# A change to a kernel

A Trainium2 kernel in Tile. Each change is traced through the code before it is run; then its result is given, and at the end why.

## The inputs

From the reference program:

~~~python
kernel_name = 'mk_xattn_seq_d1_seqx_r4_088bf2'
_drawn_inputs = setup_inputs
def setup_inputs(seed: int=0):
    np.random.seed(seed)
    _w = jnp.asarray
    def _rec_inputs():
        import jax
        import jax.numpy as jnp
        _rk = jax.random.key(seed)
        x = -0.000719 + 1.001 * jax.random.normal(jax.random.fold_in(_rk, 1), (8, 112, 320), jnp.float32)
        _lenS = 112 - jax.random.randint(jax.random.fold_in(_rk, 7), (8,), 0, max(1, 112 // 4) + 1, jnp.int32)
        _lenS2 = 375 - jax.random.randint(jax.random.fold_in(_rk, 8), (8,), 0, max(1, 375 // 4) + 1, jnp.int32)
        _ctx_2048P = jax.random.normal(jax.random.fold_in(_rk, 11), (8, 16, 512), jnp.float32)
        _ctx_2048c = jax.random.dirichlet(jax.random.fold_in(_rk, 511), 0.3 * jnp.ones((16,), jnp.float32), (8, 375))
        _ctx_2048t = jnp.einsum('bsk,bkd->bsd', _ctx_2048c, _ctx_2048P)
        _ctx_2048t = _ctx_2048t * jax.lax.rsqrt(jnp.mean(jnp.square(_ctx_2048t)) + 1e-12) * 0.953939
        ctx_2048 = 0.00257118 + 0.99863 * (_ctx_2048t + 0.3 * jax.random.normal(jax.random.fold_in(_rk, 611), (8, 375, 512), jnp.float32))
        fside_S_0 = jax.random.uniform(jax.random.fold_in(_rk, 12), (112,), jnp.float32, 0.0, 0.999706)
        return (x, ctx_2048, fside_S_0)
    x, ctx_2048, fside_S_0 = _rec_inputs()
    def _L0_xattn_setup():
        import jax, jax.numpy as jnp
        import numpy as np
        HEADS = 20
        NUM_TOKENS = 4
        IP_SCALE = 1.0
        SEM_SCALE = 0.5
        RESCALE = 1.0
        EPS = 1e-12
        def _l2norm(x, axis=-1):
            n = jnp.sqrt(jnp.sum(x * x, axis=axis, keepdims=True))
            return x / jnp.maximum(n, EPS)
        key = jax.random.key(seed)
        ks = jax.random.split(key, 10)
        B, S, C = (2, 256, 320)
        T, E = (81, 512)
        inp = {'hidden_states': jax.random.normal(ks[0], (B, S, C), jnp.float32), 'encoder_hidden_states': jax.random.normal(ks[1], (B, T, E), jnp.float32), 'spatial_mask': jax.random.uniform(ks[2], (S,), jnp.float32), 'W_q': jax.random.normal(ks[3], (C, C), jnp.float32) * C ** (-0.5), 'W_k': jax.random.normal(ks[4], (E, C), jnp.float32) * E ** (-0.5), 'W_v': jax.random.normal(ks[5], (E, C), jnp.float32) * E ** (-0.5), 'W_k_ip': jax.random.normal(ks[6], (E, C), jnp.float32) * E ** (-0.5), 'W_v_ip': jax.random.normal(ks[7], (E, C), jnp.float32) * E ** (-0.5), 'W_out': jax.random.normal(ks[8], (C, C), jnp.float32) * C ** (-0.5), 'b_out': jnp.zeros((C,), jnp.float32)}
        return inp
    _L0_xattn_all = _L0_xattn_setup()
    _L0_xattn_in = {k: v for k, v in _L0_xattn_all.items() if k in ('W_q', 'W_k', 'W_v', 'W_k_ip', 'W_v_ip', 'W_out', 'b_out')}
    del _L0_xattn_all
    return {'x': x, 'ctx_2048': ctx_2048, 'fside_S_0': fside_S_0, 'L0_xattn_W_q': _L0_xattn_in['W_q'], 'L0_xattn_W_k': _L0_xattn_in['W_k'], 'L0_xattn_W_v': _L0_xattn_in['W_v'], 'L0_xattn_W_k_ip': _L0_xattn_in['W_k_ip'], 'L0_xattn_W_v_ip': _L0_xattn_in['W_v_ip'], 'L0_xattn_W_out': _L0_xattn_in['W_out'], 'L0_xattn_b_out': _L0_xattn_in['b_out']}
def setup_inputs(seed=0):
    import zlib
    import numpy as np
    out = dict(_drawn_inputs(seed))
    spreads = {'L0_xattn_b_out': (0.0, 0.1)}
    factors = {}
    for name, (base, spread) in spreads.items():
        noise = np.random.default_rng([zlib.crc32(name.encode()), seed]).standard_normal(out[name].shape)
        drawn = base * np.exp(spread * noise) if base else spread * noise
        out[name] = jnp.asarray(drawn.astype(out[name].dtype))
    for name, factor in factors.items():
        out[name] = (out[name] * factor).astype(out[name].dtype)
    return out
~~~

## The kernel

This version passes the check below.

~~~python
from contextlib import ExitStack
import concourse.bass as bass
import concourse.tile as tile
from concourse import mybir
from concourse.masks import make_identity
from concourse._compat import with_exitstack
F32 = mybir.dt.float32
AF = mybir.ActivationFunctionType
ALU = mybir.AluOpType
AX = mybir.AxisListType
HEADS = 20
NIP = 4
SEM_SCALE = 0.5
EPS = 1e-12
@with_exitstack
def kernel_body(
    ctx: ExitStack,
    tc: tile.TileContext,
    x: bass.AP,
    ehs: bass.AP,
    smask: bass.AP,
    w_q: bass.AP,
    w_k: bass.AP,
    w_v: bass.AP,
    w_k_ip: bass.AP,
    w_v_ip: bass.AP,
    w_out: bass.AP,
    b_out: bass.AP,
    out: bass.AP,
):
    nc = tc.nc
    P = 128
    B, S, C = x.shape
    T, E = ehs.shape[1:]
    H = HEADS
    D = C // H
    TT = T - NIP
    NT = (T + P - 1) // P
    TP = NT * P
    NE = E // P
    HC = P // D
    NC = (C + P - 1) // P
    CP = NC * P
    FULL = C // P
    REST = C - FULL * P
    RG = 32
    HN = H * NIP
    KH = (TT + 1) // 2
    VW = NIP + 1 + D
    UW = TT + VW
    UV = UW - D
    SCALE = D ** -0.5
    N = B * NIP
    LEAD = 2
    GROUP = 4
    NG = H // GROUP
    BLK = TP // RG
    QN = P // RG
    WC = [UW - c * P for c in range(NT)]
    GCOL = [sum(WC[:c]) for c in range(NT + 1)]
    GW = GCOL[NT]
    UCOL = QN * GW
    assert (H, D, NC, NT, P) == (20, 16, 3, 3, 128) and RG == 2 * D
    DEAL = ((0, 1, 2, 3), (3, 2, 1, 0), (0, 1, 2, 3))
    def dealt(b, c):
        return DEAL[c] if b > 0 else DEAL[0]
    groups = [[i * HC + 2 * a + r for a in range(GROUP)] for i in range(2) for r in range(2)]
    groups.append([2 * HC + 2 * (a % 2) + a // 2 for a in range(GROUP)])
    const = ctx.enter_context(tc.tile_pool(name="const", bufs=1))
    io = ctx.enter_context(tc.tile_pool(name="io", bufs=2))
    work = ctx.enter_context(tc.tile_pool(name="work", bufs=2))
    small = ctx.enter_context(tc.tile_pool(name="small", bufs=3))
    dram = ctx.enter_context(tc.tile_pool(name="dram", bufs=2, space=bass.MemoryType.DRAM))
    ps_qd = ctx.enter_context(tc.tile_pool(name="ps_qd", bufs=4, space=bass.MemoryType.PSUM))
    ps_sc = ctx.enter_context(tc.tile_pool(name="ps_sc", bufs=2, space=bass.MemoryType.PSUM))
    ps_mm = ctx.enter_context(tc.tile_pool(name="ps_mm", bufs=2, space=bass.MemoryType.PSUM))
    turn = []
    pools = {"mm": ps_mm, "sc": ps_sc, "qd": ps_qd}
    def bank(name, spare=False):
        tag = turn.pop(0) if turn else "sc" if spare else "mm"
        return pools[tag].tile([P, 512], F32, tag=tag, name=name)
    engines = {mybir.EngineType.PE, mybir.EngineType.SP, mybir.EngineType.DVE}
    ctx.enter_context(tc.manual_schedule(engines=engines))
    prologue = ctx.enter_context(ExitStack())
    prologue.enter_context(tc.manual_schedule())
    x_sb = const.tile([S, B, C], F32, tag="x_sb", name="x_sb")
    wq_sb = const.tile([P, NC, CP], F32, tag="wq_sb", name="wq_sb")
    wk_sb = const.tile([P, NE, C], F32, tag="wk_sb", name="wk_sb")
    wv_sb = const.tile([P, NE, C], F32, tag="wv_sb", name="wv_sb")
    wip = work.tile([P, UCOL], F32, tag="u", name="wip")
    wkip_sb = wip[:, : NE * C].rearrange("p (e f) -> p e f", f=C)
    wvip_sb = wip[:, NE * C : 2 * NE * C].rearrange("p (e f) -> p e f", f=C)
    wo_sb = const.tile([P, NC, C], F32, tag="wo_sb", name="wo_sb")
    ip_sb = const.tile([N, E], F32, tag="ip_sb", name="ip_sb")
    sm_sb = const.tile([S, 1], F32, tag="sm_sb", name="sm_sb")
    bias_sb = const.tile([S, C], F32, tag="bias_sb", name="bias_sb")
    def load_channels(eng, t, w):
        eng.dma_start(t[:, :FULL, :C], w[: FULL * P, :].rearrange("(i p) f -> p i f", p=P))
        eng.dma_start(t[:REST, FULL, :C], w[FULL * P :, :])
    def load_embed(eng, t, w):
        eng.dma_start(t[:, :, :C], w.rearrange("(p e) f -> p e f", e=NE))
    def chunk(t, e):
        return t.rearrange("t (p e) -> t e p", e=NE)[:, e, :]
    def load_ctx(b):
        ct = io.tile([P, NT, E], F32, tag="ct", name=f"ct_{b}")
        if b > 0:
            v = ct.rearrange("p c e -> p (c e)").rearrange("p (j f) -> p j f", f=P)
            full = TT // RG
            nc.gpsimd.memset(v[:, full, :], 0.0)
            for a in range(QN):
                nc.sync.dma_start(
                    v[a * RG : (a + 1) * RG, :full, :],
                    ehs[b, : full * RG, a * P : (a + 1) * P].rearrange("(j i) f -> i j f", i=RG),
                )
            for a in range(QN):
                nc.sync.dma_start(
                    v[a * RG : a * RG + TT - full * RG, full, :],
                    ehs[b, full * RG : TT, a * P : (a + 1) * P],
                )
            return v
        for c in range(NT):
            rows = min(P, T - c * P)
            some = rows - rows % 16
            nc.sync.dma_start(ct[:some, c, :], ehs[b, c * P : c * P + some, :])
            if some < rows:
                nc.sync.dma_start(ct[some:rows, c, :], ehs[b, c * P + some : c * P + rows, :])
        return ct
    loaded = {0: load_ctx(0)}
    nc.scalar.dma_start(ip_sb, ehs[:, TT:, :])
    wv_in = work.tile([P, BLK, P], F32, tag="xgT", name="wv_in")
    wv_in = wv_in.rearrange("p j k -> p (j k)")[:, : NE * C].rearrange("p (e f) -> p e f", f=C)
    load_embed(nc.sync, wv_in, w_v)
    nc.sync.dma_start(x_sb[:, 0, :], x[0])
    load_channels(nc.sync, wq_sb, w_q)
    load_embed(nc.sync, wk_sb, w_k)
    loaded[1] = load_ctx(1)
    ident = const.tile([P, P], F32, tag="ident", name="ident")
    make_identity(nc, ident)
    nc.gpsimd.memset(wq_sb[REST:, FULL, :], 0.0)
    half = const.tile([P, 2, P], F32, tag="half", name="half")
    def halves(c):
        nc.gpsimd.memset(half[:, c, :], 1.0)
        for p, q in enumerate(DEAL[c]):
            nc.gpsimd.memset(half[p * RG : (p + 1) * RG, c, q * RG : (q + 1) * RG], 0.5)
    halves(0)
    hmask = const.tile([P, HC], F32, tag="hmask", name="hmask")
    nc.vector.tensor_reduce(
        hmask, ident.rearrange("p (h d) -> p h d", d=D), AX.X, ALU.add
    )
    nc.vector.tensor_scalar_mul(hmask, hmask, SCALE)
    emask = const.tile([P, 2], F32, tag="emask", name="emask")
    nc.vector.tensor_reduce(
        emask, hmask.rearrange("p (g r) -> p r g", r=2), AX.X, ALU.add
    )
    ug = const.tile([P, GCOL[NT]], F32, tag="ug", name="ug")
    for c in range(NT):
        nc.gpsimd.memset(ug[:, GCOL[c + 1] - D - 1 : GCOL[c + 1] - D], 1.0)
        nc.gpsimd.memset(ug[:, GCOL[c + 1] - D : GCOL[c + 1]], 0.0)
    NX = 2
    x_ring = []
    for i in range(NX):
        xt = const.tile([P, QN, TP], F32, tag=f"xg_{i}", name=f"xg_{i}")
        nc.gpsimd.memset(xt, 0.0)
        x_ring.append(xt)
    attn_ring = []
    for i in range(2):
        attn_ring.append(const.tile([S, CP], F32, tag=f"attn_{i}", name=f"attn_{i}"))
    def more_constants():
        halves(1)
        nc.gpsimd.memset(wo_sb[REST:, FULL, :], 0.0)
        for at in attn_ring:
            nc.gpsimd.memset(at[:, C:], 0.0)
    ipT = const.tile([P, NE, N], F32, tag="ipT", name="ipT")
    ipnT = const.tile([P, NE, N], F32, tag="ipnT", name="ipnT")
    kip = const.tile([P, NC, N], F32, tag="kip", name="kip")
    kipb = const.tile([P, NC, HC, NIP], F32, tag="kipb", name="kipb")
    vipd = dram.tile([N, C], F32, tag="vipd", name="vipd", bufs=1)
    vipx = dram.tile([H, NIP, C], F32, tag="vipx", name="vipx", bufs=1)
    def order_values():
        wv_by = wv_sb[:, :, :C].rearrange("p e (a g d) -> p e a g d", g=NG, d=D)
        for i in range(FULL):
            nc.vector.tensor_copy(
                wv_by[:, :, :, 2 * i : 2 * i + 2, :],
                wv_in[:, :, i * P : (i + 1) * P].rearrange("p e (a r d) -> p e a r d", r=2, d=D),
            )
        last = wv_in[:, :, FULL * P :].rearrange("p e (u v d) -> p e u v d", v=2, d=D)
        for v in range(2):
            nc.vector.tensor_copy(wv_by[:, :, 2 * v : 2 * v + 2, 2 * FULL, :], last[:, :, :, v, :])
    parts = [slice(n * C // 2, (n + 1) * C // 2) for n in range(2)]
    def normalised_prompts():
        sq = work.tile([N, E], F32, tag="ipn", name="ipsq", bufs=1)
        ss = small.tile([N, 1], F32, tag="ipss", name="ipss", bufs=1)
        nc.vector.tensor_tensor_reduce(
            out=sq, in0=ip_sb, in1=ip_sb, scale=1.0, scalar=0.0, op0=ALU.mult, op1=ALU.add,
            accum_out=ss,
        )
        nc.vector.tensor_scalar_max(ss, ss, EPS * EPS)
        rn = small.tile([N, 1], F32, tag="iprn", name="iprn", bufs=1)
        nc.scalar.activation(rn, ss, AF.Sqrt)
        nc.vector.reciprocal(rn, rn)
        ipn = work.tile([N, E], F32, tag="ipn", name="ipn", bufs=1)
        nc.vector.tensor_scalar(ipn, ip_sb, rn, 0.5, op0=ALU.mult, op1=ALU.mult)
        yield
        for src, dst, n in ((ipn, ipnT, "n"), (ip_sb, ipT, "r")):
            ps = bank(f"ps_ipT{n}")
            for e in range(NE):
                nc.tensor.transpose(
                    ps[:, e * N : (e + 1) * N], chunk(src, e), ident[:N, :N]
                )
            nc.vector.tensor_copy(
                dst, ps[:, : NE * N].rearrange("p (e n) -> p e n", n=N)
            )
        yield
    def prompt_projections():
        ps = bank("ps_kv")
        for e in range(NE):
            for i, w in enumerate((wkip_sb, wvip_sb)):
                for n, part in enumerate(parts):
                    m = 2 * i + n
                    nc.tensor.matmul(
                        ps[m * N : (m + 1) * N, : C // 2],
                        ipT[:, e, :],
                        w[:, e, part],
                        start=(e == 0),
                        stop=(e == NE - 1),
                    )
        kv = work.tile([P, CP], F32, tag="vip", name="kv", bufs=1)
        nc.scalar.copy(kv[:N, parts[0]], ps[:N, : C // 2])
        nc.scalar.copy(kv[:N, parts[1]], ps[N : 2 * N, : C // 2])
        nc.scalar.copy(kv[2 * N :, : C // 2], ps[2 * N :, : C // 2])
        nc.gpsimd.tensor_copy(kv[:N, C:], kv[:N, FULL * P : C])
        yield
        ps = bank("ps_kipT")
        for i in range(NC):
            nc.tensor.transpose(
                ps[:, i * N : (i + 1) * N], kv[:N, i * P : (i + 1) * P], ident[:N, :N]
            )
        nc.scalar.copy(kip, ps[:, : NC * N].rearrange("p (i n) -> p i n", n=N))
        for i in range(NC):
            nc.vector.tensor_tensor(
                kipb[:, i],
                kip[:, i, :NIP].unsqueeze(1).to_broadcast([P, HC, NIP]),
                hmask.unsqueeze(2).to_broadcast([P, HC, NIP]),
                ALU.mult,
            )
        yield
        for n, part in enumerate(parts):
            m = 2 + n
            nc.sync.dma_start(vipd[:, part], kv[m * N : (m + 1) * N, : C // 2])
        yield
    def load_inputs(b0, b1):
        nc.gpsimd.dma_start(x_sb[:, b0:b1, :], x[b0:b1].rearrange("b s c -> s b c"))
    queries = {}
    pairs = [[0]] + [list(range(b, min(b + 2, B))) for b in range(1, B, 2)]
    def project_queries(bs):
        n = len(bs)
        xT = work.tile([P, NC, 2 * S], F32, tag="xT", name=f"xT_{bs[0]}", bufs=1)
        qm = work.tile([P, NC, 2, 2 * S], F32, tag="qm", name=f"qm_{bs[0]}", bufs=2)
        qT = const.tile([P, NC, S], F32, tag="qT", name="qT") if bs[0] == 0 else None
        for j, b in enumerate(bs):
            queries[b] = (qT, qm, j)
        nc.gpsimd.memset(xT[REST:, FULL, :], 0.0)
        for i in range(NC):
            cn = min(P, C - i * P)
            if bs[0] == 0:
                ps = ps_qd.tile([P, 512], F32, tag="qd", name=f"ps_x_0_{i}")
            else:
                ps = bank(f"ps_x_{bs[0]}_{i}", spare=bs[0] > 1 and i > 0)
            for j, b in enumerate(bs):
                nc.tensor.transpose(
                    ps[:cn, j * S : (j + 1) * S], x_sb[:, b, i * P : i * P + cn], ident[:S, :S]
                )
            nc.scalar.copy(xT[:cn, i, : n * S], ps[:cn, : n * S])
            yield
        for i in range(NC):
            ps = bank(f"ps_q_{bs[0]}_{i}")
            for j in range(NC):
                nc.tensor.matmul(
                    ps[:, : n * S],
                    wq_sb[:, j, i * P : (i + 1) * P],
                    xT[:, j, : n * S],
                    start=(j == 0),
                    stop=(j == NC - 1),
                )
            for r in range(2):
                nc.vector.tensor_scalar_mul(
                    qm[:, i, r, : n * S], ps[:, : n * S], emask[:, r : r + 1]
                )
            if qT is not None:
                nc.scalar.copy(qT[:, i, :], ps[:, :S])
            yield
    st = {}
    def load_next(b):
        if 2 <= b < B:
            loaded[b] = load_ctx(b)
    def begin(b):
        s = st[b] = dict(ct=loaded.pop(b))
        s["ctxT"] = work.tile([P, NE, TP], F32, tag="ctxT", name=f"ctxT_{b}")
        if b == 0:
            nc.gpsimd.memset(s["ctxT"][:, :, T:], 0.0)
        s["kT"] = work.tile([P, NC, T], F32, tag="kT", name=f"kT_{b}")
        s["vd"] = dram.tile([TP, C], F32, tag="vd", name=f"vd_{b}")
        s["u"] = work.tile([P, UCOL], F32, tag="u", name=f"u_{b}")
        s["vr"] = work.tile([P, BLK, NG, D], F32, tag="vr", name=f"vr_{b}")
        s["ipl"] = work.tile([S, H, NIP], F32, tag="ipl", name=f"ipl_{b}")
        s["ss"] = work.tile([S, H], F32, tag="ss", name=f"ss_{b}")
        s["pvs"] = work.tile([S, H, VW], F32, tag="pvs", name=f"pvs_{b}")
        s["vip"] = work.tile([S, NIP, H, D], F32, tag="vipb", name=f"vip_{b}")
    def region(b, c):
        u = st[b]["u"].rearrange("p (q w) -> p q w", w=GW)
        return u[:, :, GCOL[c] : GCOL[c + 1]]
    def prompts_behind(b):
        nc.gpsimd.tensor_copy(
            st[b]["ctxT"][:, :, TT:T], ipnT[:, :, b * NIP : (b + 1) * NIP]
        )
    def transposed_context(b):
        begin(b)
        s = st[b]
        ct, ctxT = s["ct"], s["ctxT"]
        if b > 0:
            for c in range(NT):
                some = slice(c * QN, (c + 1) * QN)
                nc.vector.transpose(
                    ctxT[:, :, c * P : (c + 1) * P].rearrange("p e (j i) -> p j e i", i=RG),
                    ct[:, some, :].rearrange("p j (k e) -> p j e k", e=NE),
                )
                if c == NT - 1:
                    prompts_behind(b)
                yield
            return
        for c in range(NT):
            rows = min(P, TT - c * P)
            ps = bank(f"ps_c_{b}_{c}")
            for e in range(NE):
                nc.tensor.transpose(
                    ps[:, e * P : e * P + rows],
                    chunk(ct[:, c, :], e)[:rows],
                    ident[:rows, :rows],
                )
            o = ctxT[:, :, c * P : c * P + rows]
            i = ps.rearrange("p (e t) -> p e t", t=P)[:, :, :rows]
            if c % 2:
                nc.vector.tensor_copy(o, i)
            else:
                nc.scalar.copy(o, i)
            yield
    def awake(n, end=False):
        ps = bank(f"ps_w_{n}", spare=not end)
        for _ in range(n):
            nc.tensor.matmul(ps[:, :P], ident, ident, start=True, stop=True)
    def first_gram():
        ctxT = st[0]["ctxT"]
        banks = []
        for c in range(NT):
            banks.append(ps_qd.tile([P, 512], F32, tag="qd", name=f"ps_g_0_{c}"))
            if c == NT - 1:
                nc.gpsimd.tensor_copy(ctxT[:, :, TT:T], ipnT[:, :, :NIP])
            c0, c1 = c * P, min(c * P + P, T)
            for r in range(c + 1):
                for e in range(NE):
                    nc.tensor.matmul(
                        banks[r][:, c0 - r * P : c1 - r * P],
                        ctxT[:, e, r * P : (r + 1) * P],
                        ctxT[:, e, c0:c1],
                        start=(e == 0),
                        stop=(e == NE - 1),
                    )
                if c == NT - 1:
                    doubled(banks[r], r, 0)
                yield
    def doubled(ps, c, h):
        t0 = c * P
        k = min(P, TT - t0)
        g = ug[:, GCOL[c] : GCOL[c] + T - t0]
        nc.scalar.mul(g, ps[:, : T - t0], 2.0)
        nc.gpsimd.tensor_tensor(g[:, :k], g[:, :k], half[:, h, :k], ALU.mult)
    def gram(b):
        ctxT = st[b]["ctxT"]
        for c in range(NT):
            t0 = c * P
            ps = bank(f"ps_g_{b}_{c}")
            for e in range(NE):
                for p, q in enumerate(DEAL[c]):
                    s0 = q * RG if e > 0 else 0
                    nc.tensor.matmul(
                        ps[p * RG : (p + 1) * RG, s0 : T - t0],
                        ctxT[:, e, t0 + q * RG : t0 + (q + 1) * RG],
                        ctxT[:, e, t0 + s0 : T],
                        start=(e == 0),
                        stop=(e == NE - 1),
                    )
            doubled(ps, c, c % 2)
            yield
    def gram_to_groups(b, blocks):
        for q in blocks:
            for a in range(GROUP):
                nc.sync.dma_start(
                    st[b]["u"][a * RG : (a + 1) * RG, q * GW : (q + 1) * GW],
                    ug[q * RG : (q + 1) * RG, :],
                )
    def keys(b):
        s = st[b]
        if b > 0:
            nc.gpsimd.tensor_copy(s["kT"][:, :, TT:], kip[:, :, b * NIP : (b + 1) * NIP])
        for i in range(FULL):
            ps = bank(f"ps_k_{b}_{i}")
            for e in range(NE):
                nc.tensor.matmul(
                    ps[:, :TT],
                    wk_sb[:, e, i * P : (i + 1) * P],
                    s["ctxT"][:, e, :TT],
                    start=(e == 0),
                    stop=(e == NE - 1),
                )
            nc.scalar.copy(s["kT"][:, i, :TT], ps[:, :TT])
            yield
        last_keys(b, bank(f"ps_k_{b}_{FULL}", spare=0 < b < B - 1))
        yield
    def last_keys(b, ps):
        s = st[b]
        for e in range(NE):
            for n in range(2):
                nc.tensor.matmul(
                    ps[n * REST : (n + 1) * REST, : min((n + 1) * KH, TT) - n * KH],
                    wk_sb[:, e, FULL * P :],
                    s["ctxT"][:, e, n * KH : min((n + 1) * KH, TT)],
                    start=(e == 0),
                    stop=(e == NE - 1),
                )
        for n in range(2):
            t = slice(n * KH, min((n + 1) * KH, TT))
            for m in range(2):
                nc.scalar.copy(
                    s["kT"][m * REST : (m + 1) * REST, FULL, t],
                    ps[n * REST : (n + 1) * REST, : t.stop - t.start],
                )
    def values(b):
        s = st[b]
        s["vext"] = work.tile([P, NT, C], F32, tag="vext", name=f"vext_{b}", bufs=1)
        ctxT, vext = s["ctxT"], s["vext"]
        for c in range(NT):
            ps = bank(f"ps_v_{b}_{c}")
            for e in range(NE):
                nc.tensor.matmul(
                    ps[:, :C],
                    ctxT[:, e, c * P : (c + 1) * P],
                    wv_sb[:, e, :],
                    start=(e == 0),
                    stop=(e == NE - 1),
                )
            nc.scalar.copy(vext[:, c, :], ps[:, :C])
            yield
    def values_to_dram(b, eng, c0=0, c1=NT):
        s = st[b]
        if b == 0:
            eng.dma_start(
                s["vd"][c0 * P : c1 * P].rearrange("(c p) x -> p c x", p=P),
                s["vext"][:, c0:c1, :C],
            )
            return
        for c in range(c0, c1):
            q = 0
            while q < QN:
                p, n = DEAL[c].index(q), 1
                while q + n < QN and p + n < QN and DEAL[c][p + n] == q + n:
                    n += 1
                to = c * P + p * RG
                eng.dma_start(
                    s["vd"][to : to + n * RG], s["vext"][q * RG : (q + n) * RG, c, :C]
                )
                q += n
    def values_to_groups(b, c0=0, c1=NT):
        s = st[b]
        w = NG * D
        for a in range(GROUP):
            nc.sync.dma_start(
                s["vr"][a * RG : (a + 1) * RG, c0 * QN : c1 * QN].rearrange(
                    "p j g d -> p j (g d)"
                ),
                s["vd"][c0 * P : c1 * P, a * w : (a + 1) * w].rearrange("(j i) x -> i j x", i=RG),
            )
    def prompt_values(b):
        nc.sync.dma_start(
            st[b]["vip"].rearrange("p n h d -> p (n h d)"),
            vipd[b * NIP : (b + 1) * NIP, :].rearrange("n c -> (n c)").partition_broadcast(S),
        )
    def prompt_values_by_head():
        nc.sync.dma_start(
            vipx,
            vipd[N - NIP :, :].unsqueeze(0).to_broadcast([H, NIP, C]),
        )
    def load_prompt_values_by_head():
        t = io.tile([P, NT, E], F32, tag="ct", name="bd")
        st[B - 1]["xb"] = t[:S, 2, :C]
        bd = t[:HN, 0, :CP]
        nc.sync.dma_start(bd[:, :C], vipx.rearrange("h n c -> (h n) c"))
        return bd
    def own_channels(bd):
        nc.gpsimd.memset(bd[:, C:], 0.0)
        v = bd[:, :C].rearrange("p (h d) -> p h d", d=D)
        for sign, base in ((1, 0), (-1, NIP - 1)):
            nc.gpsimd.affine_select(
                out=v,
                in_=v,
                compare_op=ALU.is_ge,
                fill=0.0,
                base=base,
                pattern=[[-sign * NIP, H], [0, D]],
                channel_multiplier=sign,
            )
    def placed(b, g, chunks=range(NT)):
        s = st[b]
        for c in chunks:
            nc.gpsimd.tensor_copy(
                region(b, c)[:, :, UV - c * P :], s["vr"][:, c * QN : (c + 1) * QN, g, :]
            )
    def prompt_logits(b):
        s = st[b]
        qT = queries[b][0]
        ps = bank(f"ps_ip_{b}")
        for i in range(NC):
            hn = min(HC, H - i * HC)
            nc.tensor.matmul(
                ps[:S, i * HC * NIP : (i * HC + hn) * NIP],
                qT[:, i, :],
                kipb[:, i, :hn, :],
                start=True,
                stop=True,
            )
        nc.scalar.copy(s["ipl"], ps[:S, :HN].rearrange("p (h n) -> p h n", n=NIP))
        yield
    def scores(b, g, a, early=False, ps=None):
        s = st[b]
        _, qm, j = queries[b]
        i, r = g // 2, g % 2
        if early and (g + a // 2) % 2:
            ps = ps_qd.tile([P, 512], F32, tag="qd", name=f"ps_s_{b}_{g}_{a}")
        elif ps is None:
            ps = ps_sc.tile([P, 512], F32, tag="sc", name=f"ps_s_{b}_{g}_{a}")
        w = T if b > 0 else TT
        if i == FULL:
            r = a // 2
        nc.tensor.matmul(
            ps[:S, :w],
            qm[a * RG : (a + 1) * RG, i, r, j * S : (j + 1) * S],
            s["kT"][a * RG : (a + 1) * RG, i, :w],
            start=True,
            stop=True,
        )
        s["sc", g, a] = ps
    def probabilities(b, g, a):
        s = st[b]
        ps = s.pop(("sc", g, a))
        nmx = small.tile([S, 1], F32, tag="nmx", name=f"nmx_{b}_{g}_{a}", bufs=8)
        nc.vector.tensor_reduce(nmx, ps[:S, :TT], AX.X, ALU.max, negate=True)
        if ("p", g) not in s:
            s["p", g] = work.tile([S, GROUP, TT], F32, tag="p", name=f"p_{b}_{g}", bufs=4)
        p = s["p", g][:, a, :]
        nc.scalar.activation(p, ps[:S, :TT], AF.Exp, bias=nmx)
        if b > 0:
            nc.scalar.copy(s["ipl"][:, groups[g][a], :], ps[:S, TT:T])
        xg = x_ring[(b * NG + g) % NX]
        rows = xg[a * RG : a * RG + S // QN, :, :TT]
        eng = nc.scalar if (b, g, a) == (B - 1, NG - 1, GROUP - 1) else nc.sync
        eng.dma_start(rows, p)
    def transposed(b, g, j0=0, j1=BLK):
        xg = x_ring[(b * NG + g) % NX]
        if j1 < j0 + 1:
            return
        if ("xT", g) not in st[b]:
            st[b]["xT", g] = work.tile([P, BLK, P], F32, tag="xgT", name=f"xgT_{b}_{g}")
        xT = st[b]["xT", g]
        n = BLK // (2 if b == B - 1 or (b, g) == (0, 0) or j1 - j0 < BLK else 1)
        for j in range(j0, j1, n):
            nc.vector.transpose(
                xT[:, j : j + n].rearrange("p j (k q) -> p q j k", q=QN),
                xg[:, :, j * RG : (j + n) * RG].rearrange("p q (j k) -> p q j k", k=RG),
            )
    def product(b, g, j, heads):
        s = st[b]
        xT = s["xT", g]
        banks = s["qd", g]
        c, q = j // QN, j % QN
        p = dealt(b, c).index(q)
        for a in heads:
            nc.tensor.matmul(
                banks[a][:S, j * RG : UW],
                xT[a * RG : (a + 1) * RG, j, :S],
                region(b, c)[a * RG : (a + 1) * RG, p, q * RG :],
                start=(j == 0),
                stop=(j == BLK - 1),
            )
    def products_in(b, g, tags):
        st[b]["qd", g] = [
            pools[tag].tile([P, 512], F32, tag=tag, name=f"ps_qd_{b}_{g}_{a}")
            for a, tag in enumerate(tags)
        ]
    def multiplied(b, g):
        turned_round = b == B - 1 and g % 2 and g < NG - 1
        products_in(b, g, ("mm", "mm", "sc", "sc") if turned_round else ("qd",) * GROUP)
        for j in range(BLK):
            product(b, g, j, range(GROUP))
            yield
        del st[b]["xT", g]
    def value_sums(b, g, a0=0, a1=GROUP):
        s = st[b]
        for h, ps in list(zip(groups[g], s["qd", g]))[a0:a1]:
            nc.scalar.copy(s["pvs"][:, h, :], ps[:S, TT:UW])
    def shared(b, g, n):
        s = st[b]
        some = list(enumerate(zip(groups[g], s["qd", g])))[:n]
        t = work.tile([P, NE, TP], F32, tag="ctxT", name=f"shared_{b}_{g}")
        prods = [t[:S, a, :TT] for a, _ in some]
        p = s["p", g]
        for a, (h, ps) in some:
            nc.scalar.copy(s["pvs"][:, h, :], ps[:S, TT:UW])
            nc.scalar.copy(prods[a], ps[:S, :TT])
        yield
        for a, _ in some:
            nc.gpsimd.tensor_tensor(prods[a], prods[a], p[:, a, :], ALU.mult)
        yield
        for a, (h, _) in some:
            nc.scalar.activation(prods[a], prods[a], AF.Copy, accum_out=s["ss"][:, h : h + 1])
            yield
    def reduced(b, g, a0=0, a1=GROUP):
        s = st[b]
        for a, (h, ps) in list(enumerate(zip(groups[g], s["qd", g])))[a0:a1]:
            p = s["p", g][:, a, :]
            nc.vector.tensor_tensor_reduce(
                out=p,
                in0=ps[:S, :TT],
                in1=p,
                scale=1.0,
                scalar=0.0,
                op0=ALU.mult,
                op1=ALU.add,
                accum_out=s["ss"][:, h : h + 1],
            )
        if a1 == GROUP:
            del s["p", g]
    def with_bias(b):
        nc.gpsimd.tensor_tensor(st[b]["xb"], x_sb[:, b, :], bias_sb, ALU.add)
    def finish(b):
        s = st[b]
        eng = nc.gpsimd
        def sm(name):
            return small.tile([S, H], F32, tag=name, name=f"{name}_{b}", bufs=1)
        def sm4(name):
            return small.tile([S, H, NIP], F32, tag=name, name=f"{name}_{b}", bufs=1)
        def over_ip(t):
            return t.unsqueeze(2).to_broadcast([S, H, NIP])
        pvs = s["pvs"]
        z = pvs[:, :, NIP]
        z2 = sm("z2")
        nc.vector.scalar_tensor_tensor(z2, z, EPS * EPS, z, ALU.mult, ALU.mult)
        rn = sm("rn")
        nc.vector.tensor_tensor(rn, s["ss"], z2, ALU.max)
        zr = sm("zr")
        attn = attn_ring[b % 2]
        ah = attn[:, :C].rearrange("p (h d) -> p h d", d=D)
        def divided():
            eng.tensor_tensor(
                ah, pvs[:, :, NIP + 1 :], zr.unsqueeze(2).to_broadcast([S, H, D]), ALU.mult
            )
        yield
        nc.scalar.activation(rn, rn, AF.Sqrt)
        nc.scalar.preload_act_table(AF.Exp)
        nc.vector.reciprocal(zr, z)
        divided()
        if "xb" not in s:
            s["xb"] = work.tile([S, C], F32, tag="xb", name=f"xb_{b}", bufs=1)
            with_bias(b)
        yield
        nc.vector.reciprocal(rn, rn)
        fu = sm4("fu")
        nc.vector.tensor_tensor(fu, pvs[:, :, :NIP], over_ip(rn), ALU.mult)
        nc.vector.scalar_tensor_tensor(fu, fu, SEM_SCALE, s["ipl"], ALU.mult, ALU.add)
        mx = sm("mx")
        nc.vector.tensor_reduce(mx, fu, AX.X, ALU.max)
        nc.vector.tensor_tensor(fu, fu, over_ip(mx), ALU.subtract)
        yield
        ex = sm4("ex")
        nc.scalar.activation(ex, fu, AF.Exp)
        yield
        sx = sm("sx")
        nc.vector.tensor_reduce(sx, ex, AX.X, ALU.add)
        rx = sm("rx")
        nc.vector.reciprocal(rx, sx)
        w = sm4("w")
        nc.vector.scalar_tensor_tensor(w, ex, sm_sb, over_ip(rx), ALU.mult, ALU.mult)
        yield
        wv = work.tile([S, NIP, H, D], F32, tag="wv", name=f"wv_{b}", bufs=1)
        by = w.rearrange("p h n -> p n h").unsqueeze(3).to_broadcast([S, NIP, H, D])
        for some in (slice(0, 2), slice(2, 4)) if b == B - 2 else (slice(0, NIP),):
            eng.tensor_tensor(wv[:, some], s["vip"][:, some], by[:, some], ALU.mult)
            if some.stop < NIP:
                yield
        eng.tensor_tensor(wv[:, :2], wv[:, :2], wv[:, 2:], ALU.add)
        for i in range(2):
            if b == B - 2:
                yield
            eng.tensor_tensor(ah, ah, wv[:, i], ALU.add)
        yield
        ps = bank(f"ps_a_{b}", spare=True)
        for i in range(NC):
            nc.tensor.transpose(
                ps[:, i * S : (i + 1) * S], attn[:, i * P : (i + 1) * P], ident[:S, :S]
            )
        aT = work.tile([P, NC, S], F32, tag="aT", name=f"aT_{b}")
        nc.scalar.copy(aT, ps[:, : NC * S].rearrange("p (i s) -> p i s", s=S))
        yield
        ps = bank(f"ps_o_{b}", spare=b == B - 2)
        for i in range(NC):
            nc.tensor.matmul(
                ps[:S, :C], aT[:, i, :], wo_sb[:, i, :], start=(i == 0), stop=(i == NC - 1)
            )
        yield
        ob = work.tile([S, C], F32, tag="ob", name=f"ob_{b}", bufs=1)
        nc.vector.tensor_tensor(ob, ps[:S, :C], s["xb"], ALU.add)
        yield
        nc.sync.dma_start(out[b], ob)
        del st[b]
        yield
    def ending(b, bd):
        s = st[b]
        eng = nc.gpsimd
        h0 = FULL * HC
        def sm(name):
            return small.tile([S, H], F32, tag=name, name=f"{name}_{b}", bufs=1)
        def sm4(name):
            return small.tile([S, H, NIP], F32, tag=name, name=f"{name}_{b}", bufs=1)
        def over_ip(t):
            return t.unsqueeze(2).to_broadcast([S, H, NIP])
        pvs = s["pvs"]
        z = pvs[:, :, NIP]
        zr = sm("zr")
        attn = attn_ring[b % 2]
        def divided(on, part):
            n = part.stop - part.start
            nc.vector.reciprocal(zr[:, part], z[:, part])
            on.tensor_tensor(
                attn[:, :C].rearrange("p (h d) -> p h d", d=D)[:, part],
                pvs[:, part, NIP + 1 :],
                zr[:, part].unsqueeze(2).to_broadcast([S, n, D]),
                ALU.mult,
            )
        divided(eng, slice(0, h0))
        yield
        aT = work.tile([P, NC, S], F32, tag="aT", name=f"aT_{b}")
        def turned_attention(chunks):
            ps = bank(f"ps_a_{b}_{chunks.start}")
            for i in chunks:
                nc.tensor.transpose(
                    ps[:, i * S : (i + 1) * S], attn[:, i * P : (i + 1) * P], ident[:S, :S]
                )
            at = slice(chunks.start, chunks.stop)
            nc.scalar.copy(
                aT[:, at],
                ps[:, at.start * S : at.stop * S].rearrange("p (i s) -> p i s", s=S),
            )
        turned_attention(range(FULL))
        yield
        ps = bank("ps_bT", spare=True)
        for i in range(NC):
            nc.tensor.transpose(
                ps[:, i * HN : (i + 1) * HN], bd[:HN, i * P : (i + 1) * P], ident[:HN, :HN]
            )
        bT = work.tile([P, NC, 2 * S], F32, tag="xT", name="bT", bufs=1)[:, :, :HN]
        nc.scalar.copy(bT, ps[:, : NC * HN].rearrange("p (i k) -> p i k", k=HN))
        yield
        z2, rn = sm("z2"), sm("rn")
        eng.tensor_tensor(z2, z, z, ALU.mult)
        nc.vector.scalar_tensor_tensor(rn, z2, EPS * EPS, s["ss"], ALU.mult, ALU.max)
        nc.scalar.activation(rn, rn, AF.Sqrt)
        nc.scalar.preload_act_table(AF.Exp)
        divided(nc.vector, slice(h0, H))
        yield
        turned_attention(range(FULL, NC))
        ps_bw = bank("ps_bw")
        for i in range(NC):
            own = slice(i * RG, min((i + 1) * RG, HN))
            nc.tensor.matmul(
                ps_bw[own, :C], bT[:, i, own], wo_sb[:, i, :], start=True, stop=True
            )
        ps_o = [bank(f"ps_o_{b}_0", spare=True)]
        ps_o.append(ps_qd.tile([P, 512], F32, tag="qd", name=f"ps_o_{b}_1"))
        def projected(chunks):
            for ps, part in zip(ps_o, parts):
                for i in chunks:
                    nc.tensor.matmul(
                        ps[:S, part], aT[:, i, :], wo_sb[:, i, part], start=(i == 0), stop=False
                    )
        projected(range(FULL))
        nc.vector.reciprocal(rn, rn)
        fu, ex, w = sm4("fu"), sm4("ex"), sm4("w")
        nc.vector.tensor_tensor(fu, pvs[:, :, :NIP], over_ip(rn), ALU.mult)
        nc.vector.scalar_tensor_tensor(fu, fu, SEM_SCALE, s["ipl"], ALU.mult, ALU.add)
        mx, sx, rx = sm("mx"), sm("sx"), sm("rx")
        nc.vector.tensor_reduce(mx, fu, AX.X, ALU.max)
        nc.vector.tensor_tensor(fu, fu, over_ip(mx), ALU.subtract)
        nc.scalar.activation(ex, fu, AF.Exp)
        bw = work.tile([S, NIP, H, D], F32, tag="wv", name="bw", bufs=1)
        bw = bw.rearrange("p n h d -> p n (h d)")[:HN, 0, :]
        nc.scalar.copy(bw, ps_bw[:HN, :C])
        yield
        nc.vector.tensor_reduce(sx, ex, AX.X, ALU.add)
        nc.vector.reciprocal(rx, sx)
        nc.vector.scalar_tensor_tensor(w, ex, sm_sb, over_ip(rx), ALU.mult, ALU.mult)
        yield
        ps = bank(f"ps_wT_{b}")
        nc.tensor.transpose(ps[:HN, :S], w.rearrange("s h n -> s (h n)"), ident[:S, :S])
        wT = work.tile([P, NE, TP], F32, tag="ctxT", name=f"wT_{b}")[:, 0, :S]
        nc.scalar.copy(wT[:HN], ps[:HN, :S])
        projected(range(FULL, NC))
        for ps, part in zip(ps_o, parts):
            nc.tensor.matmul(ps[:S, part], wT[:HN], bw[:, part], start=False, stop=True)
        yield
        ob = work.tile([S, C], F32, tag="xb", name=f"ob_{b}", bufs=1)
        for ps, part in zip(ps_o, parts):
            nc.vector.tensor_tensor(ob[:, part], ps[:S, part], s["xb"][:, part], ALU.add)
            nc.sync.dma_start(out[b, :, part], ob[:, part])
        del st[b]
        yield
    def drain(*gens):
        for gen in gens:
            for _ in gen:
                pass
    steps = [(b, g) for b in range(B) for g in range(NG)]
    gens = {}
    def run(key, make, pieces=1):
        if key not in gens:
            gens[key] = make()
        for _ in range(pieces):
            next(gens[key], None)
    prompts = normalised_prompts()
    context = transposed_context(0)
    products = first_gram()
    next(prompts)
    awake(4)
    next(context)
    nc.scalar.preload_act_table(AF.Exp)
    awake(3)
    next(context)
    next(products)
    next(prompts)
    next(context)
    order_values()
    drain(products)
    drain(transposed_context(1))
    gram_to_groups(0, range(QN - 1))
    run(("v", 0), lambda: values(0))
    run(("q", 0), lambda: project_queries(pairs[0]), 3)
    run(("v", 0), None, 2)
    values_to_dram(0, nc.scalar)
    nc.gpsimd.tensor_copy(wq_sb[:, :, C:], wq_sb[:, :, FULL * P : C])
    run(("q", 0), None)
    run(("k", 0), lambda: keys(0))
    run(("q", 0), None)
    values_to_groups(0)
    for a in range(GROUP):
        scores(0, 0, a, early=True)
        probabilities(0, 0, a)
    gram_to_groups(0, (QN - 1,))
    run(("q", 0), None)
    for a in range(GROUP):
        scores(0, 1, a, early=True)
        probabilities(0, 1, a)
    load_embed(nc.sync, wkip_sb, w_k_ip)
    load_embed(nc.sync, wvip_sb, w_v_ip)
    transposed(0, 0)
    placed(0, 0)
    run(("k", 0), None, 2)
    more_constants()
    turn[:] = ["mm", "mm", "sc"]
    run(("g", 1), lambda: gram(1), NT)
    prologue.close()
    ctx.enter_context(
        tc.manual_schedule(
            engines=engines | {mybir.EngineType.Activation, mybir.EngineType.Pool}
        )
    )
    def f(b, pieces=1):
        if b >= 0:
            run(("f", b), lambda: finish(b), pieces)
    def k(b, pieces=1):
        run(("k", b), lambda: keys(b), pieces)
    def v(b, pieces=1):
        run(("v", b), lambda: values(b), pieces)
    def gr(b, pieces=1):
        run(("g", b), lambda: gram(b), pieces)
    def q(b, pieces=1):
        for bs in pairs:
            if bs[0] == b:
                run(("q", b), lambda: project_queries(bs), pieces)
    def turned(b, pieces=1):
        if LEAD <= b < B:
            run(("c", b), lambda: transposed_context(b), pieces)
    LOW, HIGH = (0, 1), (2, 3)
    def coming_scores(n, heads, tag):
        for a in heads:
            ps = pools[tag].tile([P, 512], F32, tag=tag, name=f"ps_s_{n}_{a}")
            scores(*steps[n], a, ps=ps)
    def coming_probabilities(n, heads):
        for a in heads:
            probabilities(*steps[n], a)
    def alone(n):
        for j, _ in enumerate(multiplied(*steps[n])):
            for at, heads, tag in ((0, HIGH, "sc"), (1, LOW, "mm")):
                if j == at:
                    coming_scores(n + LEAD, heads, tag)
                    coming_probabilities(n + LEAD, heads)
        transposed(*steps[n + 1])
    inputs = {7: (3, 5), 17: (5, B)}
    def pair(n):
        one, two = steps[n], steps[n + 1]
        b, g = one
        tags = ("mm", "sc") if b % 2 and g == NG - 1 else ("sc", "mm")
        ends = (BLK - 2, BLK - 1)
        products_in(b, g, ("qd",) * GROUP)
        for j in range(BLK - 2):
            product(b, g, j, range(GROUP))
            if j < 2:
                heads = (HIGH, LOW)[j]
                coming_scores(n + LEAD, heads, tags[j])
                coming_probabilities(n + LEAD, heads)
            if j == 1:
                if n == 1:
                    transposed(*two, 0, BLK // 2)
                transposed(*two, BLK // 2, BLK)
            if j % QN == QN - 1:
                placed(*two, (j // QN,))
        if n == 3:
            load_channels(nc.gpsimd, wo_sb, w_out)
            nc.gpsimd.dma_start(sm_sb, smask.unsqueeze(1))
            nc.gpsimd.dma_start(bias_sb, b_out.partition_broadcast(S))
        if n in inputs:
            load_inputs(*inputs[n])
        products_in(*two, (tags[1],) * 2 + (tags[0],) * 2)
        for there, here in ((HIGH, LOW), (LOW, HIGH)):
            product(*two, 0, there)
            for j in ends:
                product(b, g, j, here)
        del st[b]["xT", g]
        placed(*two, (NT - 1,))
        moved(b, g)
        if g > 1:
            turned(b + 2)
        if b % 2 and g in (0, NG - 1):
            f(b - 1 - (g == 0))
        if g in (1, 2):
            f(b - 1, 3 - g)
        reduced(b, g)
        value_sums(b, g)
        b, g = two
        for j in range(1, BLK - 2):
            product(b, g, j, range(GROUP))
            if j == 4:
                coming_scores(n + 1 + LEAD, HIGH, "qd")
                coming_probabilities(n + 1 + LEAD, HIGH)
            if j == 7:
                coming_scores(n + 1 + LEAD, LOW, "qd")
                coming_probabilities(n + 1 + LEAD, LOW)
        for heads in (HIGH, LOW):
            for j in ends:
                product(b, g, j, heads)
        del st[b]["xT", g]
        moved(b, g)
        if one in ((b, 2), (b, 3)):
            turned(b + 2, 1 + (one == (0, 3)))
    def moved(b, g):
        nb = b + 1
        if b % 2 == 0:
            if g in (1, 2):
                gram_to_groups(nb, (g - 1,))
            if g == 3:
                todo = [lambda: gram_to_groups(nb, (3,)), lambda: values_to_groups(nb)]
                for move in reversed(todo) if nb == B - 1 else todo:
                    move()
        else:
            if g in (0, 1):
                gram_to_groups(nb, (g,))
            if g == 2:
                values_to_groups(nb, 0, 2)
    def behind(n):
        b, g = steps[n]
        nb = b + 1
        two = steps[n + 1 : min(n + 3, len(steps) - NG + 1)]
        def tr(i):
            if i < len(two):
                transposed(*two[i], 0, BLK // (1 + i))
        if b % 2 == 0 and g == 0:
            if n == 0:
                turn[:] = ["sc", "mm"]
            else:
                turn[:] = ["qd"] * 4 + ["mm"]
                k(b)
                nc.scalar.preload_act_table(AF.Sqrt)
                f(b - 1)
                if b - 1 < B - 2:
                    prompt_values(b - 1)
            if n:
                gr(nb)
                tr(0)
            if n:
                gr(nb, 2)
                f(b - 1)
            v(nb)
            if n == 0:
                run(("pp",), prompt_projections)
            if n:
                tr(1)
                f(b - 1, 2)
            load_next(b + 2)
            if n == 0:
                load_inputs(1, 3)
        elif b % 2 == 0 and g == 2:
            turn[:] = ["qd"] * (6 + (b == 0)) + ["mm"]
            gram_to_groups(nb, (2,))
            if b == 0:
                run(("pp",), None)
            k(nb)
            q(nb, 3)
            tr(0)
            v(nb)
            q(nb)
            v(nb)
            if b == 0:
                run(("pp",), None)
            tr(1)
            values_to_dram(nb, nc.sync)
        elif b % 2 == 0 and nb < B - 1:
            turn[:] = ["qd"] * (4 + (b > 0)) + ["mm", "mm"]
            turned(b + 2)
            q(nb)
            if b > 0:
                f(b - 1)
            else:
                run(("t", b), lambda: prompt_logits(b))
            k(nb)
            tr(0)
            if b > 0:
                f(b - 1)
            gr(nb + 1, 3)
            tr(1)
            if b > 0:
                f(b - 1)
            load_next(b + 3)
            f(b)
            prompt_values(b)
        elif b % 2 == 0:
            turn[:] = ["qd"] * 4 + ["mm"]
            q(nb, 2)
            f(b - 1)
            k(nb)
            nc.scalar.preload_act_table(AF.Sqrt)
            tr(0)
            f(b - 1, 2)
            prompt_values(b)
            f(b, 2)
        elif g == 1:
            turn[:] = ["qd"] * 4 + ["mm"]
            gram_to_groups(nb, (2,))
            q(b)
            k(b)
            nc.scalar.preload_act_table(AF.Sqrt)
            k(nb)
            tr(0)
            f(b - 1)
            v(nb)
            tr(1)
            v(nb)
            f(b - 1, 3)
            values_to_dram(nb, nc.sync, 0, 2)
            if b == B - 3:
                prompt_values_by_head()
        else:
            turn[:] = ["qd"] * 3 + ["sc"]
            v(nb)
            f(b - 1)
            values_to_dram(nb, nc.sync, 2)
            tr(0)
            k(nb)
            f(b - 1, 2)
            tr(1)
            gram_to_groups(nb, (3,))
            values_to_groups(nb, 2)
        assert not turn, (b, g, turn)
    for n in range(0, len(steps) - NG, 2):
        if n:
            pair(n - 1)
        else:
            alone(n)
        b, g = steps[n]
        if not n:
            moved(b, g)
        if n < len(steps) - NG - 1:
            value_sums(b, g)
            reduced(b, g)
        else:
            reduced(b, g)
            value_sums(b, g)
        placed(*steps[n + 1])
        behind(n)
        if (b, g) == (B - 2, 2):
            bd = load_prompt_values_by_head()
    b = B - 1
    before = ("f", b - 1)
    sums = iter(())
    def coming(g, heads):
        for a in heads:
            if g == 1:
                ps = ps_qd.tile([P, 512], F32, tag="qd", name=f"ps_s_{b}_{g + LEAD}_{a}")
            else:
                ps = bank(f"ps_s_{b}_{g + LEAD}_{a}", spare=a > 1)
            scores(b, g + LEAD, a, ps=ps)
            probabilities(b, g + LEAD, a)
    places = {
        0: {0: (2, 3), 1: (0, 1)},
        1: {1: (3, 0), 2: (1, 2)},
        2: {1: (0, 1), 2: (2, 3)},
    }
    for g in range(NG):
        if g == 1:
            run(("f", b - 2), None)
        for j, _ in enumerate(multiplied(b, g)):
            coming(g, places.get(g, {}).get(j, ()))
            if g == 0 and j == 2:
                transposed(b, g + 1)
            if g == 1 and j == 2:
                run(before, None)
                own_channels(bd)
                transposed(b, g + 1)
            if g == 1 and j == 4:
                last_keys(b, ps_qd.tile([P, 512], F32, tag="qd", name=f"ps_k_{b}_{FULL}"))
                run(before, None)
                placed(b, g + 1, (0,))
                next(sums)
            if g == 2 and j == 2:
                with_bias(b)
                transposed(b, g + 1, 0, BLK // 2)
                run(before, None)
                drain(held)
                transposed(b, g + 1, BLK // 2, BLK)
            if g == 3 and j == 0:
                next(sums)
            if g == 3 and j == 3:
                placed(b, g + 1, (0,))
                run(before, None)
                transposed(b, g + 1)
                drain(sums)
        if g == NG - 1:
            break
        n = (3, 3, 2, 0)[g]
        held, sums = sums, shared(b, g, n)
        value_sums(b, g, n)
        next(sums)
        if g == 3:
            nc.scalar.preload_act_table(AF.Sqrt)
        reduced(b, g, n)
        placed(b, g + 1, range(g % 2, NT))
        if g == 3:
            run(before, None, 2)
            next(sums)
        elif g == 2:
            drain(held)
        else:
            next(sums)
    drain(sums)
    last = ending(b, bd)
    next(last)
    run(before, None)
    reduced(b, g, 0, 1)
    value_sums(b, g, 1)
    next(last)
    value_sums(b, g, 0, 1)
    reduced(b, g, 1)
    next(last)
    run(before, None, 2)
    next(last)
    next(last)
    run(before, None, 2)
    drain(last)
    drain(gens[before])
_INS = [
    "x",
    "ctx_2048",
    "fside_S_0",
    "L0_xattn_W_q",
    "L0_xattn_W_k",
    "L0_xattn_W_v",
    "L0_xattn_W_k_ip",
    "L0_xattn_W_v_ip",
    "L0_xattn_W_out",
    "L0_xattn_b_out",
]
_OUTS = [((8, 112, 320), "float32")]
def kernel(**inputs):
    import numpy as _np
    import concourse.bacc as _bacc
    import concourse.tile as _tile
    from concourse import mybir as _mybir
    from concourse.bass_utils import run_bass_kernel_spmd as _run
    nc = _bacc.Bacc("TRN2", target_bir_lowering=False, num_devices=1)
    arrays, args = {}, []
    for name in _INS:
        a = _np.ascontiguousarray(inputs[name])
        arrays[f"in_{name}_dram"] = a
        args.append(
            nc.dram_tensor(
                f"in_{name}_dram", a.shape, _mybir.dt.from_np(a.dtype), kind="ExternalInput"
            ).ap()
        )
    for i, (shape, dtype) in enumerate(_OUTS):
        dt = _mybir.dt.from_np(_np.dtype(dtype))
        args.append(nc.dram_tensor(f"out_{i}_dram", shape, dt, kind="ExternalOutput").ap())
    with _tile.TileContext(nc) as tc:
        kernel_body(tc, *args)
    r = _run(nc, [arrays], core_ids=[0])
    got = tuple(r.results[0][f"out_{i}_dram"] for i in range(len(_OUTS)))
    return got[0]
~~~

## The check

Each version is built for the chip and then run in the instruction-level simulator with its race detector on. The run must end, and the outputs must be finite and agree with the reference within bounds. A version can fail by a data race, a semaphore race, a deadlock, NaN or inf, wrong values, a read of memory that it has not written, or a refusal by the build. The simulator fills memory that was never written with NaN and refuses most reads of bytes that still belong to an earlier tile. Tile gives a tile its slot at its first write; tiles of one tag take their slots in the order in which the code first writes them, while other ready work may be reordered; a deadlock over slots is found when the kernel is built. The race detector takes semaphore waits and drains, with what follows from them, as order. Queue order serves between TensorE's matmuls and transposes, except in the row-tile case below; on another engine it does not order a compute instruction's write after an earlier compute instruction's read, whatever the distance. It also counts as data races, when nothing orders them, two engines on one PSUM bank and 32-partition quadrant, reads included; two matmuls from different row tiles of one tiling mode into one bank and quadrant; and two Pool instructions in which different Q7 cores both read or both write the same 16 partitions, the cores being counted from each operand's start partition. A wait on an engine's compute instruction covers its earlier compute instructions. Most reads of SBUF or PSUM bytes last written under another tensor's name are refused, padding included.

## Change 1, to the kernel above

~~~diff
--- before.py
+++ after.py
@@ -381,7 +381,7 @@
             ps = bank(f"ps_g_{b}_{c}")
             for e in range(NE):
                 for p, q in enumerate(DEAL[c]):
-                    s0 = q * RG if e > 0 else 0
+                    s0 = q * RG
                     nc.tensor.matmul(
                         ps[p * RG : (p + 1) * RG, s0 : T - t0],
                         ctxT[:, e, t0 + q * RG : t0 + (q + 1) * RG],
~~~

### Trace

1. The diff has one hunk, in `gram(b)`. `s0 = q * RG if e > 0 else 0` becomes `s0 = q * RG`. It alters the output slice `ps[p * RG : (p + 1) * RG, s0 : T - t0]` and the moving slice `ctxT[:, e, t0 + s0 : T]` of the `e == 0` matmuls. The bank comes from `bank(f"ps_g_{b}_{c}")`. Its reader is `doubled(ps, c, c % 2)`. No tag, pool or semaphore is edited.

2. Sizes: T = 375, E = 512, NE = 4, NT = 3, RG = 32, QN = 4, TT = 371. In `gram`, t0 is 0, 128, 256, so the width T - t0 is 375, 247, 119. With q from 0 to 3, s0 is 0, 32, 64, 96. The narrowest output is c = 2, q = 3: columns 96 to 119, 23 wide, and the moving slice is `ctxT[:, e, 352:375]`, also 23. Shapes agree and no slice is empty, so the operands stay legal.

3. Is accumulation disturbed? Each p owns one 32-partition quadrant, since the output is `ps[p * RG : (p + 1) * RG, ...]`. The `start=(e == 0)` matmul clears the bits of the bank in its own quadrant only, as the Trainium skill states for a first matmul's zero region on trn2. The later e = 1..3 matmuls of that quadrant cover exactly the same columns s0 to T - t0, so they add to what e = 0 wrote. The sums in columns from s0 on are those of the old version.

4. Which columns does nobody write now? For c = 0, DEAL[0] = (0, 1, 2, 3): quadrant 0 writes columns 0..374, quadrant 1 writes 32..374, quadrant 2 writes 64..374, quadrant 3 writes 96..374. For c = 1, DEAL[1] = (3, 2, 1, 0): quadrant 0 writes only 96..246, and quadrant 3 writes all 0..246. For c = 2 the layout is as for c = 0 with end 119. In the old version the e = 0 matmul started at column 0 in every quadrant, so every cell of `ps[:, : T - t0]` was written once.

5. Does a reader touch the omitted triangle? `doubled` runs `nc.scalar.mul(g, ps[:, : T - t0], 2.0)`: all 128 partitions, columns from 0. For c = 0 that includes partitions 32..63 at columns 0..31, partitions 64..95 at 0..63, partitions 96..127 at 0..95. None of these is written under `ps_g_1_0`.

6. Would the triangle's values matter later? `product` takes `region(b, c)[..., p, q * RG :]` with `p = dealt(b, c).index(q)`, so columns below q * RG are never multiplied. As numbers the omitted part is dead, so F does not follow from the products. The ScalarE read in step 5 still occurs, before that slicing.

7. What is in those bytes at the first call? It is `run(("g", 1), lambda: gram(1), NT)` with `turn[:] = ["mm", "mm", "sc"]`. The "mm" tag has 2 slots. The last "mm" tiles before it are `ps_k_0_1` and `ps_k_0_2`, from `run(("k", 0), None, 2)`; for b = 0 `spare=0 < b < B - 1` is false, so the second is "mm" too. `ps_g_1_0` therefore succeeds `ps_k_0_1`, which wrote `ps[:, :TT]`, 128 partitions by 371 columns. Partitions 32..63, columns 0..31 still carry bytes of `ps_k_0_1`.

8. Could a memset or another writer under the new name cover them? Between `bank(...)` and `doubled` the printed code holds only the four e passes of matmuls. `first_gram` writes whole 128-partition banks from column 0, but it serves b = 0 alone and uses other tiles. Nothing fills the triangle, so the read meets another tile's data.

9. Could a race come earlier? The matmuls keep the same quadrants and the full 128 rows of the array (`ctxT[:, e, ...]` spans all partitions), so no different row tiles arise. The reader and writers still overlap in tracked regions of the same tile, and slot reuse still orders behind the old tile's readers. No new unordered pair appears.

10. Weighing: the build has legal shapes and unchanged slots. The first `doubled` of `gram(1)` is certain to read cells of its bank not written under its own name, on every schedule. The forecast is a refused read of another tile's bytes, met at c = 0 of batch 1.

Verdict before the run: it reads memory that it has not written, or goes out of bounds (chance of passing: 3 in 100).

### Result

The version read memory that it had not written, or went out of bounds.

~~~text
RuntimeError: Attempt to read data for psum tensor ps_g_1_0_425 (id: 31) accessed memory that's potentially conflicting with
  - ps_k_0_1_398 (line 81, id: 29)
~~~

## Trying a fix

Step 7 found this fault: the message's `ps_g_1_0_425` (id 31) is the bank read, and `ps_k_0_1_398` (line 81, id 29) is its slot's former tile. The repair tried here confines `doubled`'s read for later batches to each quadrant's written columns.

~~~diff
--- before.py
+++ after.py
@@ -369,9 +369,11 @@
                     doubled(banks[r], r, 0)
                 yield
-    def doubled(ps, c, h):
+    def doubled(ps, c, h, deal=None):
         t0 = c * P
         k = min(P, TT - t0)
         g = ug[:, GCOL[c] : GCOL[c] + T - t0]
-        nc.scalar.mul(g, ps[:, : T - t0], 2.0)
+        for p, q in enumerate(deal or (0,)):
+            rows = slice(p * RG, (p + 1) * RG) if deal else slice(0, P)
+            nc.scalar.mul(g[rows, q * RG :], ps[rows, q * RG : T - t0], 2.0)
         nc.gpsimd.tensor_tensor(g[:, :k], g[:, :k], half[:, h, :k], ALU.mult)
     def gram(b):
@@ -390,5 +392,5 @@
                         stop=(e == NE - 1),
                     )
-            doubled(ps, c, c % 2)
+            doubled(ps, c, c % 2, DEAL[c])
             yield
     def gram_to_groups(b, blocks):
~~~

Each ScalarE read now covers exactly one quadrant's matmul columns. The skipped cells of `ug` keep finite values from batch 0, whose full-width `doubled` wrote them; `half` is 1.0 there, and `product` slices them away. Slots and tags are unchanged. The remaining risk is the new waits: four ScalarE instructions replace one per bank, but all four come before the Pool multiplication and Tile orders them. A pass is likely. Chance of passing: 90 in 100.

The patched version passed the check.

The pass confirms that reading each quadrant from `q * RG` on removes the refused read, and that the three-argument call in `first_gram` still works. The narrowed matmuls stay and no ordering beyond what the data needs is added, so the patch cures the fault; it gives up the single ScalarE evacuation of each later bank for four. The change narrowed writes in `gram` alone, so no other place needs mending. It was not run on a chip.

## Why change 1 failed

The deciding rule, that bytes of an earlier tile may not be read, comes from the check's text and the message. Before the change the `e == 0` pass protected these lines: it wrote every column of every quadrant that `doubled` reads.

By the code a chip would likely not be harmed by the failing version: the triangle reaches `ug` and `u`, but `product` starts at `q * RG`, and the leftovers at c = 0 of batch 1, finite keys, are only doubled. Not run.

The trace in hindsight. Steps 5, 7 and 8 decided it and hold: the full-width read, the slot's previous owner, and no other writer.

The failing run settles that the build accepts the narrower matmuls. It does not test step 6, since it stopped at the read. The patched version bears that step out: its triangle in `ug` holds batch 0's leftovers instead of the later batch's `e == 0` partial sums, and the outputs still agree with the reference.

To carry over. When the writes to a tile are narrowed, compare them with every later read of that tile: a full-width read still reaches the dropped bytes, even if no later product uses them.
